# A change to a kernel

A Trainium2 kernel in raw Bass for eight cores. Each change is traced through the code before it is run; then its result is given, and at the end why.

## The inputs

From the reference program:

~~~python
kernel_name = 'mk_seq_postln_d1_jaxref_1024_7b060e'
def setup_inputs(seed: int = 0):
    np.random.seed(seed)
    _w = jnp.asarray
    def _L0_attn_setup():
        import jax, jax.numpy as jnp
        import numpy as np
        import math
        B, S, E, H = (2, 2048, 1024, 16)
        D = E // H
        WINDOW = 512
        EPS = 1e-05
        def _layernorm(x, gamma, beta):
            mu = jnp.mean(x, axis=-1, keepdims=True)
            var = jnp.var(x, axis=-1, keepdims=True)
            return (x - mu) * jax.lax.rsqrt(var + EPS) * gamma + beta
        key = jax.random.key(seed)
        ks = jax.random.split(key, 5)
        return {'x': jax.random.normal(ks[0], (B, S, E), jnp.float32), 'W_qkv': jax.random.normal(ks[1], (E, 3 * E), jnp.float32) * E ** (-0.5), 'b_qkv': jax.random.normal(ks[2], (3 * E,), jnp.float32) * 0.02, 'q_gamma': jnp.ones((D,), jnp.float32), 'q_beta': jnp.zeros((D,), jnp.float32), 'k_gamma': jnp.ones((D,), jnp.float32), 'k_beta': jnp.zeros((D,), jnp.float32), 'W_out': jax.random.normal(ks[3], (E, E), jnp.float32) * E ** (-0.5), 'b_out': jax.random.normal(ks[4], (E,), jnp.float32) * 0.02}
    _L0_attn_in = _L0_attn_setup()
    def _L0_ffn_setup():
        import jax, jax.numpy as jnp
        import numpy as np
        EPS_RMS = 1e-06
        EPS_ACT = 1e-05
        def simple_rms_norm(x):
            ms = jnp.mean(jnp.square(x), axis=-1, keepdims=True)
            return x * jax.lax.rsqrt(ms + EPS_RMS)
        def activation_quant(x):
            absmax = jnp.max(jnp.abs(jax.lax.stop_gradient(x)), axis=-1, keepdims=True)
            scale = 127.0 / jnp.clip(absmax, EPS_ACT, None)
            q = jnp.clip(jnp.round(x * scale), -128.0, 127.0) / scale
            return x + jax.lax.stop_gradient(q - x)
        key = jax.random.key(seed)
        k1, k2, k3 = jax.random.split(key, 3)
        B, S, D_IN, D_OUT = (8, 8192, 1024, 1024)
        x = jax.random.normal(k1, (B, S, D_IN), dtype=jnp.float32)
        w_int8 = jax.random.randint(k2, (D_OUT, D_IN), -128, 128, dtype=jnp.int32)
        weight_scale = jnp.float32(127.0 / 0.06)
        bias = jax.random.normal(k3, (D_OUT,), dtype=jnp.float32) * 0.01
        return {'x': x, 'w_int8': w_int8, 'weight_scale': weight_scale, 'bias': bias}
    _L0_ffn_in = _L0_ffn_setup()
    _d = {
        "L0_attn_x": _L0_attn_in["x"],
        "L0_attn_W_qkv": _L0_attn_in["W_qkv"],
        "L0_attn_b_qkv": _L0_attn_in["b_qkv"],
        "L0_attn_q_gamma": _L0_attn_in["q_gamma"],
        "L0_attn_q_beta": _L0_attn_in["q_beta"],
        "L0_attn_k_gamma": _L0_attn_in["k_gamma"],
        "L0_attn_k_beta": _L0_attn_in["k_beta"],
        "L0_attn_W_out": _L0_attn_in["W_out"],
        "L0_attn_b_out": _L0_attn_in["b_out"],
        "L0_ffn_w_int8": _L0_ffn_in["w_int8"],
        "L0_ffn_weight_scale": _L0_ffn_in["weight_scale"],
        "L0_ffn_bias": _L0_ffn_in["bias"],
    }
    _x0 = _d["L0_attn_x"]
    _d["L0_attn_x"] = jax.random.normal(jax.random.fold_in(jax.random.key(seed), 1), (8, 2048, 1024), dtype=_x0.dtype)
    del _x0
    return _d
~~~

## The kernel

This version passes the check below. Parts that the changes do not touch are left out, as marked.

~~~python
import numpy as np
import ml_dtypes
import contextlib
import math
import concourse.bass as bass
import concourse.mybir as mybir
from concourse.bass_utils import run_bass_kernel_spmd
F32 = mybir.dt.float32
BF16 = mybir.dt.bfloat16
I32 = mybir.dt.int32
AF = mybir.ActivationFunctionType
ALU = mybir.AluOpType
AX = mybir.AxisListType
BF16NP = ml_dtypes.bfloat16
S = 2048
E = 1024
H = 16
D = 64
NT = S // 128
NG = NT // 4
NP = NG * 8
ALPHA = 0.5
MAGIC = 12582912.0
DEN = 2.0 ** -60
NKEY = 63
FIRST, LAST = -4, 42
U_R4 = ([(4, 0, 0, 4)], "diag0")
U_R3 = ([(3, 0, 0, 4)], "far3")
U_R20 = ([(2, 0, 0, 3), (0, 384, 0, 1)], "far23")
U_R57 = ([(5, 0, 1, 3), (7, 384, 3, 1)], "diag03")
U_R16 = ([(1, 0, 0, 2), (6, 256, 2, 2)], "far1diag2")
U_R6 = ([(6, 256, 2, 2)], "diag2")
def units(g):
    return [U_R4, U_R57, U_R6] if g == 0 else [U_R4, U_R3, U_R20, U_R57, U_R16]
def base(p):
    return 3 * p if p < 8 else 24 + 5 * (p - 8)
def pv_units(s, j):
    out = []
    if 0 <= s < NP:
        out += [(s, i) for i in {3: [0, 1], 4: [2]}.get(j, [])]
    if 8 <= s - 1 < NP:
        out += [(s - 1, i) for i in {0: [3], 1: [4]}.get(j, [])]
    return out
def proj_tile(s):
    g, c = s // 8 - 1, s % 8
    return 4 * g + c - 1 if 1 <= c <= 4 and 0 <= g < NG else None
def ffn_tile(s):
    t = proj_tile(s - 4)
    return t
def chunk(s):
    return s + 4 if 0 <= s + 4 < NP else None
def v_unit(s):
    v = s + 4
    return (v // 8, v % 4, v % 8 // 4) if 0 <= v < NP else None
def build_nc():
    nc = bass.Bass("TRN2", target_bir_lowering=False)
    def dram(n, shape, dt_=F32):
        return nc.dram_tensor(n, shape, dt_, kind="ExternalInput").ap()
    d_x = dram("x", [S, E])
    d_xT = dram("xT", [NG, 128, 8, 512])
    d_wqk = dram("wqk", [8, 128, 8, 256])
    d_wv = dram("wv", [128, 8, E])
    d_wo = dram("wo", [128, 8, E])
    d_w8 = dram("w8", [128, 8, E], I32)
    d_cv = dram("cv", [128, 32])
    d_bo = dram("bo", [128, E])
    d_fb = dram("fb", [128, E])
    d_cb = dram("cb", [128, 896], BF16)
    d_pc = dram("pc", [128, 128])
    d_out = nc.dram_tensor("out", [S, E], F32, kind="ExternalOutput").ap()
    st = contextlib.ExitStack()
    with st:
        def sb(n, s, dt_):
            return st.enter_context(nc.sbuf_tensor(n, s, dt_)).ap()
        def ps(n, s, dt_):
            return st.enter_context(nc.psum_tensor(n, s, dt_)).ap()
        def sem(n):
            return st.enter_context(nc.semaphore(n))
        wqk = sb("wqk_s", [128, 8 * 8 * 256], BF16).rearrange("p (c k n) -> p c k n", k=8, n=256)
        wv = sb("wv_s", [128, 8 * E], BF16).rearrange("p (k n) -> p k n", n=E)
        wo = sb("wo_s", [128, 8 * E], BF16).rearrange("p (k n) -> p k n", n=E)
        wf = sb("wf_s", [128, 8 * E], BF16).rearrange("p (k n) -> p k n", n=E)
        xT = [sb("xT%d" % i, [128, 8 * 512], BF16).rearrange("p (k n) -> p k n", n=512)
              for i in range(2)]
# ... lines 85 to 89 left out
        xh_all = sb("xh", [128, 4 * E], F32)
        xh = [xh_all[:, i * E:(i + 1) * E] for i in range(4)]
        wst = [xh_all[:, i * 2048:(i + 1) * 2048] for i in range(2)]
# ... lines 93 to 103 left out
        bo = sb("bo_s", [128, E], BF16)
        fb = sb("fb_s", [128, E], BF16)
# ... lines 106 to 111 left out
        wmean = [sb("wmean%d" % i, [128, 32], F32) for i in range(2)]
        gmax = sb("gmax", [128, 8], F32)
        stats = [sb("stats%d" % i, [128, 32], F32) for i in range(4)]
        gq8, bq8, kap, eps5, eps6, lden = [hv[:, i:i + 1] for i in range(6)]
# ... lines 116 to 119 left out
        ov = [ps("ov%d" % i, [128, 512], F32) for i in range(2)]
        d0 = ps("d0", [128, 512], F32)
        d1 = ps("d1", [128, 512], F32)
        d1b = d1.bitcast(BF16)
        s_const = sem("const_in")
        s_wst = [sem("wst_in%d" % i) for i in range(2)]
        s_xT = [sem("xT_in%d" % i) for i in range(2)]
        s_wv, s_wo, s_w8, s_rep = sem("wv_in"), sem("wo_in"), sem("w8_in"), sem("rep_in")
        s_xh = [sem("xh_in%d" % i) for i in range(4)]
        s_o = [sem("out_done%d" % i) for i in range(4)]
        s_bmm = sem("bias_mm")
        s_z = sem("z_done")
        s_var = sem("var_done")
        s_gd = sem("guard_done")
        s_C = sem("shift_done")
        s_V = sem("v_done")
        s_S = sem("scores_done")
        s_pv = sem("pv_done")
        s_proj = sem("proj_done")
        s_q8T = sem("q8T_done")
        s_ffn = sem("ffn_done")
        s_dv = sem("dve_step")
        s_pre = sem("dve_prepared")
        s_cen = sem("w_centred")
        s_nq = sem("zq_read")
        s_nk = sem("zk_read")
        s_q8s = sem("q8s_ready")
        s_kp = sem("keys_ready")
        s_cr = sem("crep_ready")
        s_qp = sem("queries_ready")
        s_vev = sem("v_ready")
        s_at = sem("attn_ready")
        s_h = sem("h_ready")
        s_mv = sem("h_stats")
        s_mr = sem("h_shift")
        s_ms = sem("x1_ms")
# ... lines 156 to 166 left out
        s_rec = sem("rec_ready")
        s_r1 = sem("h_rstd")
        s_x1 = sem("x1_ready")
        s_r2 = sem("x1_rms")
        s_r3 = sem("y_rstd")
        s_pl = sem("pool_prepared")
        s_sq = sem("sq_ready")
        s_pm = sem("masked")
        s_bd = sem("bd_ready")
        s_xb = sem("xh_bias")
        s_xf = sem("x1_bias")
        def half(ap, h):
            return ap[:, h * 512:(h + 1) * 512]
        def both(ap, c0, c1):
            return ap.rearrange("p (h n) -> p h n", n=512)[:, :, c0:c1]
        def sync_program(e):
            e.dma_start(out=cv, in_=d_cv).then_inc(s_const, 16)
            e.dma_start(out=cb, in_=d_cb).then_inc(s_const, 16)
            e.dma_start(out=pc, in_=d_pc).then_inc(s_const, 16)
            for c in range(8):
                if c >= 2:
                    e.wait_ge(s_cen, c - 1)
                e.dma_start(out=wst[c % 2].rearrange("p (k n) -> p k n", n=256), in_=d_wqk[c]
                            ).then_inc(s_wst[c % 2], 16)
            for t in range(NT):
                if t < 4:
                    e.wait_ge(s_cen, 8)
                else:
                    e.wait_ge(s_out, t - 3)
                    e.dma_start(out=d_out[(t - 4) * 128:(t - 3) * 128, :], in_=xh[t % 4]
                                ).then_inc(s_o[t % 4], 16)
                    e.wait_ge(s_o[t % 4], 16 * (t // 4))
                e.dma_start(out=xh[t % 4], in_=d_x[t * 128:(t + 1) * 128, :]
                            ).then_inc(s_xh[t % 4], 16)
            for t in range(NT - 4, NT):
                e.wait_ge(s_out, t + 1)
                e.dma_start(out=d_out[t * 128:(t + 1) * 128, :], in_=xh[t % 4]
                            ).then_inc(s_o[t % 4], 16)
            for i in range(4):
                e.wait_ge(s_o[i], 16 * (NT // 4))
        def tensor_program(e):
            free = {}
            def take(bank):
                if bank in free:
                    e.wait_ge(*free[bank])
            def z(n, i):
                g, c = n // 8, n % 8
                take("d0")
                if i == 0:
                    e.wait_ge(s_xT[g % 2], 16 * (g // 2 + 1))
                    if g == 0:
                        e.wait_ge(s_cen, c + 1)
                for k in range(8):
                    m = e.matmul(d0, wqk[:, c, k, i * 128:(i + 1) * 128], xT[g % 2][:, k, :],
                                 start=(k == 0), stop=(k == 7))
                m.then_inc(s_z, 1)
                free["d0"] = (s_zb, 2 * n + i + 1)
            def var(n, i):
                take("d1")
                e.wait_ge(s_sq, 2 * n + i + 1)
                e.matmul(d1, blk, sq[i], start=True, stop=True).then_inc(s_var, 1)
                free["d1"] = (s_lnv, 2 * n + i + 1)
            def guard(n):
                take("d1")
                e.wait_ge(s_q8s, n + 1)
                e.wait_ge(s_bd, n + 1)
                for i in range(4):
                    m = e.matmul(d1[:, i * 128:(i + 1) * 128], q8s[:, i * 128:(i + 1) * 128],
                                 bd[:, i * 128:(i + 1) * 128], start=True, stop=True)
                m.then_inc(s_gd, 1)
                free["d1"] = (s_cr, n + 1)
            def shift(n):
                take("d1")
                for i in range(4):
                    m = e.matmul(d1[:, i * 128:(i + 1) * 128], crep[:, i * 128:(i + 1) * 128],
                                 id32, start=True, stop=True)
                m.then_inc(s_C, 1)
                free["d1"] = (s_qp, n + 1)
            def v(s):
                g, i, hf = v_unit(s)
                take("d0")
                if s == FIRST:
                    e.wait_ge(s_wv, 16)
                for k in range(8):
                    m = e.matmul(d0, xT[g % 2][:, k, i * 128:(i + 1) * 128], half(wv[:, k], hf),
                                 start=(k == 0), stop=(k == 7))
                m.then_inc(s_V, 1)
                free["d0"] = (s_vev, s + 5)
            def proj(t, hf):
                g, i = t // 4, t % 4
                take("d0")
                e.wait_ge(s_at, 8 * g + 8)
                for k in range(8):
                    m = e.matmul(d0, qa[g % 2][:, k, i * 128:(i + 1) * 128], half(wo[:, k], hf),
                                 start=(k == 0), stop=(k == 7))
                m.then_inc(s_proj, 1)
                free["d0"] = (s_h, 2 * t + hf + 1)
            def ffn(t, hf):
                take("d0")
                e.wait_ge(s_q8e, t + 1)
                if t == 0:
                    e.wait_ge(s_w8, 16)
                for k in range(8):
                    m = e.matmul(d0, q8T[t % 2][:, k * 128:(k + 1) * 128], half(wf[:, k], hf),
                                 start=(k == 0), stop=(k == 7))
                m.then_inc(s_ffn, 1)
                free["d0"] = (s_y, 2 * t + hf + 1)
            def q8_transposes(t):
                take("d1")
                e.wait_ge(s_q8, t + 1)
                for k in range(8):
                    m = e.transpose(d1b[:, k * 128:(k + 1) * 128],
                                    q8[t % 2][:, k * 128:(k + 1) * 128], ident)
                m.then_inc(s_q8T, 1)
                free["d1"] = (s_q8e, t + 1)
            def scores(p, u):
                g, c = p // 8, p % 8
                k = base(p) + u
                if u == 0:
                    e.wait_ge(s_qp, p + 1)
                if k >= 2:
                    e.wait_ge(s_exp, k - 1)
                for r, col, q0, nq in units(g)[u][0]:
                    slot = (4 * g - 4 + r) % 8
                    for h in range(2):
                        m = e.matmul(sc[k % 2][:, h * 512 + col:h * 512 + col + nq * 128],
                                     kT[64 * h:64 * h + 64, c, slot * 128:(slot + 1) * 128],
                                     qa[g % 2][64 * h:64 * h + 64, c, q0 * 128:(q0 + nq) * 128],
                                     start=True, stop=True)
                m.then_inc(s_S, 1)
            def pv(p, u):
                g, c = p // 8, p % 8
                k = base(p) + u
                if u == 0:
                    if p:
                        e.wait_ge(s_at, p)
                    e.wait_ge(s_vev, 8 * g + 4 * (c // 4) + 4)
                e.wait_ge(s_pm, k + 1)
                pieces = units(g)[u][0]
                last_u = len(units(g)) - 1
                for i, (r, col, q0, nq) in enumerate(pieces):
                    slot = (4 * g - 4 + r) % 8
                    for h in range(2):
                        m = e.matmul(ov[h][:, q0 * 128:(q0 + nq) * 128],
                                     vt[:, slot, c, 64 * h:64 * h + 128],
                                     pT[k % 4][:, h * 512 + col:h * 512 + col + nq * 128],
                                     start=(u == 0), stop=(u == last_u and i == len(pieces) - 1))
                m.then_inc(s_pv, 1)
            e.wait_ge(s_const, 48)
            e.matmul(d0[:, 0:16], pc, cv[:, 8:24], start=True, stop=True).then_inc(s_bmm, 1)
            free["d0"] = (s_pre, 2)
            for s in range(FIRST, LAST):
                n, vs = chunk(s), v_unit(s)
                tp, tf = proj_tile(s), ffn_tile(s)
                tq = proj_tile(s - 3)
                for j in range(5):
                    if 0 <= s < NP and j < len(units(s // 8)):
                        scores(s, j)
                    if n is not None and j < 2:
                        z(n, j)
                    if vs is not None and j == 2:
                        v(s)
                    if j >= 3 and tp is not None:
                        proj(tp, j - 3)
                    if j >= 3 and tf is not None:
                        ffn(tf, j - 3)
                    for p, u in pv_units(s, j):
                        pv(p, u)
                    if j == 0 and tq is not None:
                        q8_transposes(tq)
                    if n is not None and 1 <= j <= 2:
                        var(n, j - 1)
                    if j == 3 and chunk(s - 1) is not None:
                        guard(n - 1 if n is not None else NP - 1)
                    if j == 4 and chunk(s - 1) is not None:
                        e.wait_ge(s_cr, chunk(s - 1) + 1)
                        shift(chunk(s - 1))
                    if s == 4 and j >= 3:
                        take("d0")
                        e.wait_ge(s_wo, 16)
                        for k in range(8):
                            m = e.matmul(d0, bvr[:, k, :], half(wo[:, k], j - 3),
# ... lines 349 to 351 left out
        def vector_program(e):
            step = [0]
            def mark(i):
                step[0] += 1
                i.then_inc(s_dv, 1)
            def centre(c):
                w = wst[c % 2].rearrange("p (s u) -> p s u", u=64)
                wm = wmean[c % 2]
                e.wait_ge(s_wst[c % 2], 16 * (c // 2 + 1))
                mark(e.tensor_reduce(out=wm, in_=w, axis=AX.X, op=ALU.add))
                e.wait_ge(s_dv, step[0])
                mark(e.tensor_single_scalar(out=wm, in_=wm, scalar=1.0 / 64, op=ALU.mult))
                e.wait_ge(s_dv, step[0])
                e.tensor_tensor(
                    out=wqk[:, c].rearrange("p k (s u) -> p (k s) u", u=64), in0=w,
                    in1=wm.rearrange("p (s u) -> p s u", u=1).broadcast_to([128, 32, 64]),
                    op=ALU.subtract).then_inc(s_cen, 1)
            def scale_q(n):
                e.wait_ge(s_rstd, n + 1)
                e.tensor_mul(nrm, zb[0], half(lnv, 0)).then_inc(s_nq, 1)
            def queries(n):
                g, c = n // 8, n % 8
                e.wait_ge(s_nq, n + 1)
                if n:
                    e.wait_ge(s_gd, n)
                e.tensor_scalar(out=q8s, in0=nrm, scalar1=gq8, scalar2=bq8,
                                op0=ALU.mult, op1=ALU.add).then_inc(s_q8s, 1)
                e.wait_ge(s_q8s, n + 1)
                if g >= 2:
# ... lines 381 to 383 left out
            def keys(n):
                g, c = n // 8, n % 8
                e.wait_ge(s_q8s, n + 1)
                e.tensor_mul(nrm, zb[1], half(lnv, 1)).then_inc(s_nk, 1)
                e.wait_ge(s_nk, n + 1)
                if n >= 16:
                    e.wait_ge(s_S, base(n - 7))
                slot = (4 * g) % 8
                e.tensor_scalar(out=kT[:, c, slot * 128:(slot + 4) * 128], in0=nrm,
                                scalar1=ALPHA, scalar2=None, op0=ALU.add).then_inc(s_kp, 1)
            def guard_max(n):
                dv = d1.rearrange("p (s u) -> p s u", u=64)
                e.wait_ge(s_gd, n + 1)
                if n < 8:
                    mark(e.tensor_reduce(out=gmax[:, 0:2], in_=dv[:, 0:2, 0:1], axis=AX.X,
                                         op=ALU.max, negate=True))
                    mark(e.tensor_reduce(out=gmax[:, 2:8], in_=dv[:, 2:8, 0:NKEY], axis=AX.X,
                                         op=ALU.max, negate=True))
                else:
                    mark(e.tensor_reduce(out=gmax, in_=dv[:, :, 0:NKEY], axis=AX.X, op=ALU.max,
                                         negate=True))
                e.wait_ge(s_dv, step[0])
                if n:
                    e.wait_ge(s_C, n)
                else:
                    e.wait_ge(s_pre, 2)
                e.tensor_tensor(
                    out=crep.rearrange("p (s u) -> p s u", u=64),
                    in0=dv[:, :, 63:64].broadcast_to([128, 8, 64]),
                    in1=gmax.rearrange("p (s u) -> p s u", u=1).broadcast_to([128, 8, 64]),
                    op=ALU.add).then_inc(s_cr, 1)
            def shift_queries(n):
                q = qa[n // 8 % 2][:, n % 8, :]
                e.wait_ge(s_C, n + 1)
                e.tensor_add(q, d1, q).then_inc(s_qp, 1)
            def v_evict(s):
                g, i, hf = v_unit(s)
                e.wait_ge(s_V, s + 5)
                dst = vt[:, (4 * g + i) % 8, 4 * hf:4 * hf + 4, :].rearrange(
                    "p c (s u) -> p c s u", u=64)
                e.tensor_copy(out=dst[:, :, 0:3:2, :],
                              in_=d0.rearrange("p (c s u) -> p c s u", s=2, u=64)
                              ).then_inc(s_vev, 1)
            def attn_out(p):
                g, c = p // 8, p % 8
                e.wait_ge(s_rec, p + 1)
                for h in range(2):
                    r = slice(64 * h, 64 * h + 64)
                    m = e.tensor_mul(qa[g % 2][r, c, :], ov[h][r, :], rec[r, :])
                    if h == 0:
                        mark(m)
                    else:
                        m.then_inc(s_at, 1)
            def h_evict(t, hf):
                L = stats[t % 4]
                e.wait_ge(s_proj, 2 * t + hf + 1)
                if hf == 0:
                    e.wait_ge(s_xb, t + 1)
                h = half(xh[t % 4], hf)
                e.tensor_add(h, d0, h).then_inc(s_h, 1)
                e.wait_ge(s_h, 2 * t + hf + 1)
                mark(e.bn_stats(out=L[:, 6 * hf:6 * hf + 6], in_=h))
                if hf == 1:
                    e.wait_ge(s_dv, step[0])
                    e.bn_aggr(out=L[:, 12:14], in_=L[:, 0:12]).then_inc(s_mv, 1)
            def first_norm(t):
                L, x1 = stats[t % 4], xh[t % 4]
                e.wait_ge(s_r1, t + 1)
                e.tensor_scalar(out=L[:, 23:24], in0=L[:, 12:13], scalar1=L[:, 14:15],
                                scalar2=-1.0, op0=ALU.mult, op1=ALU.mult).then_inc(s_mr, 1)
                e.tensor_scalar(out=L[:, 15:16], in0=L[:, 13:14], scalar1=L[:, 14:15],
                                scalar2=L[:, 14:15], op0=ALU.mult, op1=ALU.mult
                                ).then_inc(s_ms, 1)
                e.wait_ge(s_x1, t + 1)
                mark(e.tensor_reduce(out=L[:, 17:18], in_=x1, axis=AX.X, op=ALU.max,
                                     apply_absolute_value=True))
            def quant_scales(t):
                L = stats[t % 4]
                e.wait_ge(s_r2, t + 1)
                e.wait_ge(s_dv, step[0])
                mark(e.tensor_scalar(out=L[:, 18:19], in0=L[:, 17:18], scalar1=L[:, 16:17],
                                     scalar2=1e-5, op0=ALU.mult, op1=ALU.max))
                e.wait_ge(s_dv, step[0])
                mark(e.reciprocal(out=L[:, 19:20], in_=L[:, 18:19]))
                mark(e.tensor_scalar(out=L[:, 21:22], in0=L[:, 18:19], scalar1=wsr,
                                     scalar2=1.0 / 127, op0=ALU.mult, op1=ALU.mult))
                e.wait_ge(s_dv, step[0] - 1)
                mark(e.tensor_scalar(out=L[:, 20:21], in0=L[:, 19:20], scalar1=L[:, 16:17],
                                     scalar2=127.0, op0=ALU.mult, op1=ALU.mult))
            def quantise(t):
                L, x1 = stats[t % 4], xh[t % 4]
                e.wait_ge(s_dv, step[0])
                if t:
                    e.wait_ge(s_q8, t)
                if t >= 2:
                    e.wait_ge(s_q8T, t - 1)
                for hf in range(2):
                    e.wait_ge(s_dv, step[0])
                    mark(e.tensor_scalar(out=qtmp, in0=half(x1, hf), scalar1=L[:, 20:21],
                                         scalar2=MAGIC, op0=ALU.mult, op1=ALU.add))
                    e.wait_ge(s_dv, step[0])
                    m = e.tensor_scalar(out=half(q8[t % 2], hf), in0=qtmp, scalar1=MAGIC,
                                        scalar2=None, op0=ALU.subtract)
                    if hf == 0:
                        mark(m)
                    else:
                        m.then_inc(s_q8, 1)
            def q8T_evict(t):
                e.wait_ge(s_q8T, t + 1)
                if t >= 2:
                    e.wait_ge(s_ffn, 2 * (t - 1))
                e.tensor_copy(out=q8T[t % 2], in_=d1b).then_inc(s_q8e, 1)
            def y_evict(t, hf):
                L = stats[t % 4]
# ... lines 498 to 501 left out
                e.scalar_tensor_tensor(out=y, in0=d0, scalar=L[:, 21:22], in1=y,
                                       op0=ALU.mult, op1=ALU.add).then_inc(s_y, 1)
                e.wait_ge(s_y, 2 * t + hf + 1)
                mark(e.bn_stats(out=L[:, 6 * hf:6 * hf + 6], in_=y))
                if hf == 1:
                    e.wait_ge(s_dv, step[0])
                    e.bn_aggr(out=L[:, 12:14], in_=L[:, 0:12]).then_inc(s_mv2, 1)
            def second_norm(t):
                L, y = stats[t % 4], xh[t % 4]
                e.wait_ge(s_r3, t + 1)
                e.tensor_scalar(out=y, in0=y, scalar1=L[:, 12:13], scalar2=L[:, 14:15],
                                op0=ALU.subtract, op1=ALU.mult).then_inc(s_out, 1)
            mark(e.memset(eps5, 1e-5))
            mark(e.memset(eps6, 1e-6))
# ... lines 516 to 519 left out
            mark(e.scalar_tensor_tensor(out=kap, in0=gk, scalar=-ALPHA, in1=cv[:, 3:4],
                                        op0=ALU.mult, op1=ALU.add))
            e.wait_ge(s_dv, step[0])
            mark(e.tensor_scalar(out=hv[:, 6:8], in0=cv[:, 5:7], scalar1=gk, scalar2=None,
                                 op0=ALU.mult))
            e.tensor_scalar(out=hv[:, 8:10], in0=cv[:, 5:7], scalar1=kap, scalar2=None,
                            op0=ALU.mult).then_inc(s_pre, 1)
            e.wait_ge(s_bmm, 1)
            e.tensor_copy(out=bqk, in_=d0[:, 0:16]).then_inc(s_pre, 1)
            centre(0)
            centre(1)
            for s in range(FIRST, LAST):
                n = chunk(s)
                m1, m2 = chunk(s - 1), chunk(s - 2)
                tp, tf = proj_tile(s), ffn_tile(s)
                tb, tq, to = proj_tile(s - 1), proj_tile(s - 3), ffn_tile(s - 1)
                if m1 is not None:
                    scale_q(m1)
                if m2 is not None:
                    shift_queries(m2)
                if m1 is not None:
                    queries(m1)
                    keys(m1)
                if tq is not None:
                    q8T_evict(tq)
                if s + 6 < 8:
                    centre(s + 6)
                if tb is not None:
                    first_norm(tb)
                if to is not None:
                    second_norm(to)
                if v_unit(s) is not None:
                    v_evict(s)
                if 0 <= s - 1 < NP:
                    attn_out(s - 1)
                if tb is not None:
                    quant_scales(tb)
                for hf in range(2):
                    if tp is not None:
                        h_evict(tp, hf)
                    if tf is not None:
                        y_evict(tf, hf)
                    if s == 4:
                        if hf == 0:
                            e.wait_ge(s_rep, 32)
                        e.wait_ge(s_bmm, 2 + hf)
                        e.tensor_add(half(bo, hf), d0, half(bo, hf)).then_inc(s_bo, 1)
                    if hf == 0 and m1 is not None:
                        guard_max(m1)
                if tb is not None:
                    quantise(tb)
                if s == -1:
                    e.tensor_copy(out=bvr, in_=cv[:, 24:32].rearrange("p (k u) -> p k u", u=1)
                                  .broadcast_to([128, 8, 128])).then_inc(s_pre, 1)
        def scalar_program(e):
            step = [0]
            def mark(i):
                step[0] += 1
                i.then_inc(s_ac, 1)
            def z_evict(n, i):
                e.wait_ge(s_z, 2 * n + i + 1)
                if n:
                    e.wait_ge(s_nk if i else s_nq, n)
                else:
                    e.wait_ge(s_pre, 2)
                col = 8 * i + n % 8
                e.activation(out=zb[i], in_=d0, func=AF.Identity, bias=bqk[:, col:col + 1]
                             ).then_inc(s_zb, 1)
            def ln_var(n, i):
                e.wait_ge(s_var, 2 * n + i + 1)
                e.activation(out=half(lnv, i), in_=d1, func=AF.Ln, bias=eps5).then_inc(s_lnv, 1)
            def exp_unit(p, u):
                k = base(p) + u
                e.wait_ge(s_S, k + 1)
                if k >= 4:
                    e.wait_ge(s_pv, k - 3)
                if units(p // 8)[u] is U_R6:
                    e.activation(out=both(pT[k % 4], 256, 512), in_=both(sc[k % 2], 256, 512),
                                 func=AF.Exp).then_inc(s_exp, 1)
                else:
                    e.activation(out=pT[k % 4], in_=sc[k % 2], func=AF.Exp).then_inc(s_exp, 1)
            def denominators(p):
                e.wait_ge(s_pv, base(p + 1))
                if p:
                    e.wait_ge(s_at, p)
                mark(e.activation(out=rec[0:64, :], in_=ov[0][64:128, :], func=AF.Ln,
                                  scale=DEN))
                mark(e.activation(out=rec[64:128, :], in_=ov[1][0:64, :], func=AF.Ln,
                                  scale=DEN))
                e.wait_ge(s_ac, step[0])
                e.activation(out=rec, in_=rec, func=AF.Exp, bias=lden, scale=-1.0).then_inc(s_rec, 1)
            def rstd(L, c_in, c_out, eps, ready):
                mark(e.activation(out=L[:, 22:23], in_=L[:, c_in:c_in + 1], func=AF.Ln, bias=eps))
                e.wait_ge(s_ac, step[0])
                e.activation(out=L[:, c_out:c_out + 1], in_=L[:, 22:23], func=AF.Exp, scale=-0.5
                             ).then_inc(ready, 1)
            def first_norm(t):
                L, x1 = stats[t % 4], xh[t % 4]
                e.wait_ge(s_mr, t + 1)
                e.activation(out=x1, in_=x1, func=AF.Identity, bias=L[:, 23:24],
                             scale=L[:, 14:15]).then_inc(s_x1, 1)
            for s in range(FIRST, LAST):
                n = chunk(s)
                tb, to = proj_tile(s - 1), ffn_tile(s - 1)
                if 0 <= s < NP:
                    exp_unit(s, 0)
                if tb is not None:
                    e.wait_ge(s_mv, tb + 1)
                    rstd(stats[tb % 4], 13, 14, eps5, s_r1)
                if to is not None:
                    e.wait_ge(s_mv2, to + 1)
                    rstd(stats[to % 4], 13, 14, eps5, s_r3)
                if n is not None:
                    z_evict(n, 0)
                if tb is not None:
                    first_norm(tb)
                if 0 <= s < NP:
                    exp_unit(s, 1)
                if n is not None:
                    z_evict(n, 1)
                    ln_var(n, 0)
                if 0 <= s - 1 < NP:
                    denominators(s - 1)
                if 0 <= s < NP:
                    exp_unit(s, 2)
                if n is not None:
                    ln_var(n, 1)
                if tb is not None:
                    e.wait_ge(s_ms, tb + 1)
                    rstd(stats[tb % 4], 15, 16, eps6, s_r2)
                if 8 <= s < NP:
                    exp_unit(s, 3)
                if n is not None:
                    e.wait_ge(s_lnv, 2 * n + 2)
                    e.activation(out=lnv, in_=lnv, func=AF.Exp, scale=-0.5).then_inc(s_rstd, 1)
                if 8 <= s < NP:
                    exp_unit(s, 4)
        def gpsimd_program(e):
            def square(n, i):
                e.wait_ge(s_zb, 2 * n + i + 1)
                if n:
                    e.wait_ge(s_var, 2 * n + i - 1)
                e.tensor_mul(sq[i], zb[i], zb[i]).then_inc(s_sq, 1)
            def mask(p, u):
                k = base(p) + u
                t = pT[k % 4]
                how = units(p // 8)[u][1]
                far, diag = masks[:, 0:128], masks[:, 256:384]
                e.wait_ge(s_exp, k + 1)
                def on(c0, c1, m):
                    w = c1 - c0
                    mb = m.rearrange("p (h n) -> p h n", h=1).broadcast_to([128, 2, w])
                    return e.tensor_mul(both(t, c0, c1), both(t, c0, c1), mb)
                if how == "diag0":
                    m = on(0, 128, diag)
                elif how == "far3":
                    m = on(384, 512, far)
                elif how == "far23":
                    m = on(256, 512, masks[:, 0:256])
                elif how == "far1diag2":
                    m = on(128, 384, masks[:, 128:384])
                elif how == "diag2":
                    m = on(256, 384, diag)
                else:
                    on(0, 128, diag)
                    m = on(384, 512, diag)
                m.then_inc(s_pm, 1)
            def guard_keys(n):
                g, c = n // 8, n % 8
                e.wait_ge(s_kp, n + 1)
                if n:
                    e.wait_ge(s_gd, n)
                src = kT[:, c, :].rearrange("p (i n) -> p i n", n=128)
                at = [((4 * g + i - 1) % 8 if g or i else 0) for i in range(4)]
                for h in range(2):
                    dst = bd.rearrange("p (i n) -> p i n", n=128)[:, :, 64 * h:64 * h + NKEY]
                    for i0, i1 in [(0, 1), (1, 4)]:
                        m = e.tensor_scalar(out=dst[:, i0:i1, :],
                                            in0=src[:, at[i0]:at[i0] + i1 - i0, 0:NKEY],
                                            scalar1=gkh[h], scalar2=kaph[h],
                                            op0=ALU.mult, op1=ALU.add)
                m.then_inc(s_bd, 1)
            def add_bias(t, row, ready):
                e.tensor_add(xh[t % 4], xh[t % 4], row).then_inc(ready, 1)
            e.dma_start(out=xT[0], in_=d_xT[0]).then_inc(s_xT[0], 16)
            e.dma_start(out=wv, in_=d_wv).then_inc(s_wv, 16)
            e.dma_start(out=xT[1], in_=d_xT[1]).then_inc(s_xT[1], 16)
            e.dma_start(out=bo, in_=d_bo).then_inc(s_rep, 16)
            e.dma_start(out=fb, in_=d_fb).then_inc(s_rep, 16)
            e.dma_start(out=wo, in_=d_wo).then_inc(s_wo, 16)
            e.dma_start(out=wf, in_=d_w8).then_inc(s_w8, 16)
            e.memset(vt[:, :, :, 64:128], 1.0)
            e.wait_ge(s_pre, 1)
            for h in range(2):
                col = bd.rearrange("p (i n) -> p i n", n=128)[:, :, 64 * h + 63:64 * h + 64]
                m = e.tensor_copy(out=col, in_=kaph[h].rearrange("p (i u) -> p i u", u=1)
                                  .broadcast_to([128, 4, 1]))
            m.then_inc(s_pl, 1)
            e.wait_ge(s_pl, 1)
            for s in range(FIRST, LAST):
                n, m1 = chunk(s), chunk(s - 1)
                tx, tg = proj_tile(s + 1), proj_tile(s - 2)
                if s >= 4 and s % 8 == 4 and s // 8 + 2 < NG:
                    g = s // 8 + 2
                    e.wait_ge(s_V, 8 * (g - 2) + 8)
                    e.wait_ge(s_z, 16 * (g - 2) + 16)
                    e.dma_start(out=xT[g % 2], in_=d_xT[g]).then_inc(s_xT[g % 2], 16)
                for j in range(5):
                    if n is not None and 1 <= j <= 2:
                        square(n, j - 1)
                    if j == 2 and m1 is not None:
                        guard_keys(m1)
                    if 0 <= s < NP and j < len(units(s // 8)):
                        mask(s, j)
                    if j == 3 and tx is not None:
                        if tx == 0:
                            e.wait_ge(s_bo, 2)
                        e.wait_ge(s_xh[tx % 4], 16 * (tx // 4 + 1))
                        add_bias(tx, bo, s_xb)
                    if j == 3 and tg is not None:
                        if tg == 0:
                            e.wait_ge(s_rep, 32)
                        e.wait_ge(s_q8, tg + 1)
                        add_bias(tg, fb, s_xf)
        with nc.Block() as block:
            @block.sync
            def _(e):
                sync_program(e)
            @block.tensor
            def _(e):
                tensor_program(e)
            @block.vector
            def _(e):
                vector_program(e)
            @block.scalar
            def _(e):
                scalar_program(e)
            @block.gpsimd
            def _(e):
                gpsimd_program(e)
    return nc
def constants():
    i = np.arange(128)
    far = (i[:, None] > i[None, :]).astype(np.float32)
    diag = (i[:, None] <= i[None, :]).astype(np.float32)
    eye = np.eye(128, dtype=np.float32)
    blk = (i[:, None] // 64 == i[None, :] // 64).astype(np.float32) / 64
    cb = np.concatenate([eye, eye / 32, blk, far, far, diag, diag], axis=1).astype(BF16NP)
    return cb, eye - blk
def kernel(L0_attn_x, L0_attn_W_qkv, L0_attn_b_qkv, L0_attn_q_gamma,
# ... lines 770 to 777 left out
    for i, a in enumerate([L0_attn_q_gamma, L0_attn_q_beta, L0_attn_k_gamma, L0_attn_k_beta]):
        cv[:, i] = np.tile(np.asarray(a, np.float32), 2)
# ... lines 780 to 783 left out
    def by_partition(a):
        return np.ascontiguousarray(a.reshape(8, 128, E).transpose(1, 0, 2))
    com = {
# ... lines 787 to 793 left out
        "bo": np.tile(np.asarray(L0_attn_b_out, np.float32), (128, 1)),
        "fb": np.tile(np.asarray(L0_ffn_bias, np.float32), (128, 1)),
# ... lines 796 to 804 left out
~~~

## The check

Each version is built for the chip and then run in the instruction-level simulator with its race detector on. The run must end, and the outputs must be finite and agree with the reference within bounds. A version can fail by a data race, a semaphore race, a deadlock, NaN or inf, wrong values, a read of memory that it has not written, or a refusal by the build. The simulator fills memory that was never written with NaN and refuses most reads of bytes that still belong to an earlier tile. The race detector takes semaphore waits and drains, with what follows from them, as order. Queue order serves between TensorE's matmuls and transposes, except in the row-tile case below; on another engine it does not order a compute instruction's write after an earlier compute instruction's read, whatever the distance. It also counts as data races, when nothing orders them, two engines on one PSUM bank and 32-partition quadrant, reads included; two matmuls from different row tiles of one tiling mode into one bank and quadrant; and two Pool instructions in which different Q7 cores both read or both write the same 16 partitions, the cores being counted from each operand's start partition. A wait on an engine's compute instruction covers its earlier compute instructions. Most reads of SBUF or PSUM bytes last written under another tensor's name are refused, padding included.

## Change 1, to the kernel above

~~~diff
--- before.py
+++ after.py
@@ -23,7 +23,7 @@
 MAGIC = 12582912.0
 DEN = 2.0 ** -60
 NKEY = 63
-FIRST, LAST = -4, 42
+FIRST, LAST = -3, 42
 U_R4 = ([(4, 0, 0, 4)], "diag0")
 U_R3 = ([(3, 0, 0, 4)], "far3")
 U_R20 = ([(2, 0, 0, 3), (0, 384, 0, 1)], "far23")
@@ -48,10 +48,10 @@
     t = proj_tile(s - 4)
     return t
 def chunk(s):
-    return s + 4 if 0 <= s + 4 < NP else None
-def v_unit(s):
-    v = s + 4
-    return (v // 8, v % 4, v % 8 // 4) if 0 <= v < NP else None
+    return s + 3 if 0 <= s + 3 < NP else None
+def v_units(s):
+    return [(v, v // 8, v % 4, v % 8 // 4)
+            for v in {-3: [], -2: [0, 1], -1: [2, 3]}.get(s, [s + 4]) if v < NP]
 def build_nc():
     nc = bass.Bass("TRN2", target_bir_lowering=False)
     def dram(n, shape, dt_=F32):
@@ -124,7 +124,8 @@
         s_const = sem("const_in")
         s_wst = [sem("wst_in%d" % i) for i in range(2)]
         s_xT = [sem("xT_in%d" % i) for i in range(2)]
-        s_wv, s_wo, s_w8, s_rep = sem("wv_in"), sem("wo_in"), sem("w8_in"), sem("rep_in")
+        s_wv = [sem("wv_in%d" % i) for i in range(2)]
+        s_wo, s_w8, s_rep = sem("wo_in"), sem("w8_in"), sem("rep_in")
         s_xh = [sem("xh_in%d" % i) for i in range(4)]
         s_o = [sem("out_done%d" % i) for i in range(4)]
         s_bmm = sem("bias_mm")
@@ -140,6 +141,7 @@
         s_ffn = sem("ffn_done")
         s_dv = sem("dve_step")
         s_pre = sem("dve_prepared")
+        s_wm = sem("w_mean")
         s_cen = sem("w_centred")
         s_nq = sem("zq_read")
         s_nk = sem("zk_read")
@@ -170,6 +172,7 @@
         s_r2 = sem("x1_rms")
         s_r3 = sem("y_rstd")
         s_pl = sem("pool_prepared")
+        s_cen2 = sem("w_centred_second_half")
         s_sq = sem("sq_ready")
         s_pm = sem("masked")
         s_bd = sem("bd_ready")
@@ -186,11 +189,13 @@
             for c in range(8):
                 if c >= 2:
                     e.wait_ge(s_cen, c - 1)
+                    e.wait_ge(s_cen2, c - 1)
                 e.dma_start(out=wst[c % 2].rearrange("p (k n) -> p k n", n=256), in_=d_wqk[c]
                             ).then_inc(s_wst[c % 2], 16)
             for t in range(NT):
                 if t < 4:
                     e.wait_ge(s_cen, 8)
+                    e.wait_ge(s_cen2, 8)
                 else:
                     e.wait_ge(s_out, t - 3)
                     e.dma_start(out=d_out[(t - 4) * 128:(t - 3) * 128, :], in_=xh[t % 4]
@@ -216,6 +221,7 @@
                     e.wait_ge(s_xT[g % 2], 16 * (g // 2 + 1))
                     if g == 0:
                         e.wait_ge(s_cen, c + 1)
+                        e.wait_ge(s_cen2, c + 1)
                 for k in range(8):
                     m = e.matmul(d0, wqk[:, c, k, i * 128:(i + 1) * 128], xT[g % 2][:, k, :],
                                  start=(k == 0), stop=(k == 7))
@@ -242,16 +248,17 @@
                                  id32, start=True, stop=True)
                 m.then_inc(s_C, 1)
                 free["d1"] = (s_qp, n + 1)
-            def v(s):
-                g, i, hf = v_unit(s)
+            def v(u, g, i, hf):
                 take("d0")
-                if s == FIRST:
-                    e.wait_ge(s_wv, 16)
+                if u % 8 == 0:
+                    e.wait_ge(s_xT[g % 2], 16 * (g // 2 + 1))
+                if u % 4 == 0 and g == 0:
+                    e.wait_ge(s_wv[hf], 16)
                 for k in range(8):
                     m = e.matmul(d0, xT[g % 2][:, k, i * 128:(i + 1) * 128], half(wv[:, k], hf),
                                  start=(k == 0), stop=(k == 7))
                 m.then_inc(s_V, 1)
-                free["d0"] = (s_vev, s + 5)
+                free["d0"] = (s_vev, u + 1)
             def proj(t, hf):
                 g, i = t // 4, t % 4
                 take("d0")
@@ -316,7 +323,7 @@
             e.matmul(d0[:, 0:16], pc, cv[:, 8:24], start=True, stop=True).then_inc(s_bmm, 1)
             free["d0"] = (s_pre, 2)
             for s in range(FIRST, LAST):
-                n, vs = chunk(s), v_unit(s)
+                n = chunk(s)
                 tp, tf = proj_tile(s), ffn_tile(s)
                 tq = proj_tile(s - 3)
                 for j in range(5):
@@ -324,8 +331,9 @@
                         scores(s, j)
                     if n is not None and j < 2:
                         z(n, j)
-                    if vs is not None and j == 2:
-                        v(s)
+                    if j == 2:
+                        for vu in v_units(s):
+                            v(*vu)
                     if j >= 3 and tp is not None:
                         proj(tp, j - 3)
                     if j >= 3 and tf is not None:
@@ -358,14 +366,17 @@
                 w = wst[c % 2].rearrange("p (s u) -> p s u", u=64)
                 wm = wmean[c % 2]
                 e.wait_ge(s_wst[c % 2], 16 * (c // 2 + 1))
+                if c >= 2:
+                    e.wait_ge(s_cen2, c - 1)
                 mark(e.tensor_reduce(out=wm, in_=w, axis=AX.X, op=ALU.add))
                 e.wait_ge(s_dv, step[0])
-                mark(e.tensor_single_scalar(out=wm, in_=wm, scalar=1.0 / 64, op=ALU.mult))
-                e.wait_ge(s_dv, step[0])
+                e.tensor_single_scalar(out=wm, in_=wm, scalar=1.0 / 64, op=ALU.mult
+                                       ).then_inc(s_wm, 1)
+                e.wait_ge(s_wm, c + 1)
                 e.tensor_tensor(
-                    out=wqk[:, c].rearrange("p k (s u) -> p (k s) u", u=64), in0=w,
-                    in1=wm.rearrange("p (s u) -> p s u", u=1).broadcast_to([128, 32, 64]),
-                    op=ALU.subtract).then_inc(s_cen, 1)
+                    out=wqk[:, c, 0:4].rearrange("p k (s u) -> p (k s) u", u=64),
+                    in0=w[:, 0:16], in1=wm[:, 0:16].rearrange("p (s u) -> p s u", u=1)
+                    .broadcast_to([128, 16, 64]), op=ALU.subtract).then_inc(s_cen, 1)
             def scale_q(n):
                 e.wait_ge(s_rstd, n + 1)
                 e.tensor_mul(nrm, zb[0], half(lnv, 0)).then_inc(s_nq, 1)
@@ -416,9 +427,8 @@
                 q = qa[n // 8 % 2][:, n % 8, :]
                 e.wait_ge(s_C, n + 1)
                 e.tensor_add(q, d1, q).then_inc(s_qp, 1)
-            def v_evict(s):
-                g, i, hf = v_unit(s)
-                e.wait_ge(s_V, s + 5)
+            def v_evict(u, g, i, hf):
+                e.wait_ge(s_V, u + 1)
                 dst = vt[:, (4 * g + i) % 8, 4 * hf:4 * hf + 4, :].rearrange(
                     "p c (s u) -> p c s u", u=64)
                 e.tensor_copy(out=dst[:, :, 0:3:2, :],
@@ -447,13 +457,15 @@
                     e.wait_ge(s_dv, step[0])
                     e.bn_aggr(out=L[:, 12:14], in_=L[:, 0:12]).then_inc(s_mv, 1)
             def first_norm(t):
-                L, x1 = stats[t % 4], xh[t % 4]
+                L = stats[t % 4]
                 e.wait_ge(s_r1, t + 1)
                 e.tensor_scalar(out=L[:, 23:24], in0=L[:, 12:13], scalar1=L[:, 14:15],
                                 scalar2=-1.0, op0=ALU.mult, op1=ALU.mult).then_inc(s_mr, 1)
                 e.tensor_scalar(out=L[:, 15:16], in0=L[:, 13:14], scalar1=L[:, 14:15],
                                 scalar2=L[:, 14:15], op0=ALU.mult, op1=ALU.mult
                                 ).then_inc(s_ms, 1)
+            def abs_max(t):
+                L, x1 = stats[t % 4], xh[t % 4]
                 e.wait_ge(s_x1, t + 1)
                 mark(e.tensor_reduce(out=L[:, 17:18], in_=x1, axis=AX.X, op=ALU.max,
                                      apply_absolute_value=True))
@@ -527,12 +539,11 @@
             e.wait_ge(s_bmm, 1)
             e.tensor_copy(out=bqk, in_=d0[:, 0:16]).then_inc(s_pre, 1)
             centre(0)
-            centre(1)
             for s in range(FIRST, LAST):
-                n = chunk(s)
                 m1, m2 = chunk(s - 1), chunk(s - 2)
                 tp, tf = proj_tile(s), ffn_tile(s)
-                tb, tq, to = proj_tile(s - 1), proj_tile(s - 3), ffn_tile(s - 1)
+                tb, tc, tq, to = (proj_tile(s - 1), proj_tile(s - 2), proj_tile(s - 3),
+                                  ffn_tile(s - 1))
                 if m1 is not None:
                     scale_q(m1)
                 if m2 is not None:
@@ -542,18 +553,19 @@
                     keys(m1)
                 if tq is not None:
                     q8T_evict(tq)
-                if s + 6 < 8:
-                    centre(s + 6)
-                if tb is not None:
-                    first_norm(tb)
+                if s + 4 < 8:
+                    centre(s + 4)
+                if tc is not None:
+                    quant_scales(tc)
+                    quantise(tc)
                 if to is not None:
                     second_norm(to)
-                if v_unit(s) is not None:
-                    v_evict(s)
+                for vu in v_units(s):
+                    v_evict(*vu)
                 if 0 <= s - 1 < NP:
                     attn_out(s - 1)
                 if tb is not None:
-                    quant_scales(tb)
+                    first_norm(tb)
                 for hf in range(2):
                     if tp is not None:
                         h_evict(tp, hf)
@@ -567,7 +579,7 @@
                     if hf == 0 and m1 is not None:
                         guard_max(m1)
                 if tb is not None:
-                    quantise(tb)
+                    abs_max(tb)
                 if s == -1:
                     e.tensor_copy(out=bvr, in_=cv[:, 24:32].rearrange("p (k u) -> p k u", u=1)
                                   .broadcast_to([128, 8, 128])).then_inc(s_pre, 1)
@@ -623,43 +635,51 @@
                 tb, to = proj_tile(s - 1), ffn_tile(s - 1)
                 if 0 <= s < NP:
                     exp_unit(s, 0)
-                if tb is not None:
-                    e.wait_ge(s_mv, tb + 1)
-                    rstd(stats[tb % 4], 13, 14, eps5, s_r1)
+                if n is not None:
+                    z_evict(n, 0)
                 if to is not None:
                     e.wait_ge(s_mv2, to + 1)
                     rstd(stats[to % 4], 13, 14, eps5, s_r3)
-                if n is not None:
-                    z_evict(n, 0)
-                if tb is not None:
-                    first_norm(tb)
                 if 0 <= s < NP:
                     exp_unit(s, 1)
                 if n is not None:
                     z_evict(n, 1)
                     ln_var(n, 0)
+                if tb is not None:
+                    e.wait_ge(s_mv, tb + 1)
+                    rstd(stats[tb % 4], 13, 14, eps5, s_r1)
                 if 0 <= s - 1 < NP:
                     denominators(s - 1)
                 if 0 <= s < NP:
                     exp_unit(s, 2)
                 if n is not None:
                     ln_var(n, 1)
-                if tb is not None:
-                    e.wait_ge(s_ms, tb + 1)
-                    rstd(stats[tb % 4], 15, 16, eps6, s_r2)
                 if 8 <= s < NP:
                     exp_unit(s, 3)
                 if n is not None:
                     e.wait_ge(s_lnv, 2 * n + 2)
                     e.activation(out=lnv, in_=lnv, func=AF.Exp, scale=-0.5).then_inc(s_rstd, 1)
+                if tb is not None:
+                    first_norm(tb)
                 if 8 <= s < NP:
                     exp_unit(s, 4)
+                if tb is not None:
+                    e.wait_ge(s_ms, tb + 1)
+                    rstd(stats[tb % 4], 15, 16, eps6, s_r2)
         def gpsimd_program(e):
             def square(n, i):
                 e.wait_ge(s_zb, 2 * n + i + 1)
                 if n:
                     e.wait_ge(s_var, 2 * n + i - 1)
                 e.tensor_mul(sq[i], zb[i], zb[i]).then_inc(s_sq, 1)
+            def centre(c):
+                w = wst[c % 2].rearrange("p (s u) -> p s u", u=64)
+                wm = wmean[c % 2]
+                e.wait_ge(s_wm, c + 1)
+                e.tensor_tensor(
+                    out=wqk[:, c, 4:8].rearrange("p k (s u) -> p (k s) u", u=64),
+                    in0=w[:, 16:32], in1=wm[:, 16:32].rearrange("p (s u) -> p s u", u=1)
+                    .broadcast_to([128, 16, 64]), op=ALU.subtract).then_inc(s_cen2, 1)
             def mask(p, u):
                 k = base(p) + u
                 t = pT[k % 4]
@@ -702,12 +722,6 @@
             def add_bias(t, row, ready):
                 e.tensor_add(xh[t % 4], xh[t % 4], row).then_inc(ready, 1)
             e.dma_start(out=xT[0], in_=d_xT[0]).then_inc(s_xT[0], 16)
-            e.dma_start(out=wv, in_=d_wv).then_inc(s_wv, 16)
-            e.dma_start(out=xT[1], in_=d_xT[1]).then_inc(s_xT[1], 16)
-            e.dma_start(out=bo, in_=d_bo).then_inc(s_rep, 16)
-            e.dma_start(out=fb, in_=d_fb).then_inc(s_rep, 16)
-            e.dma_start(out=wo, in_=d_wo).then_inc(s_wo, 16)
-            e.dma_start(out=wf, in_=d_w8).then_inc(s_w8, 16)
             e.memset(vt[:, :, :, 64:128], 1.0)
             e.wait_ge(s_pre, 1)
             for h in range(2):
@@ -716,10 +730,21 @@
                                   .broadcast_to([128, 4, 1]))
             m.then_inc(s_pl, 1)
             e.wait_ge(s_pl, 1)
+            centre(0)
             for s in range(FIRST, LAST):
                 n, m1 = chunk(s), chunk(s - 1)
+                if s == -3:
+                    e.dma_start(out=wv[:, :, 0:512], in_=d_wv[:, :, 0:512]).then_inc(s_wv[0], 16)
+                if s == -1:
+                    e.dma_start(out=wv[:, :, 512:E], in_=d_wv[:, :, 512:E]).then_inc(s_wv[1], 16)
+                    e.dma_start(out=xT[1], in_=d_xT[1]).then_inc(s_xT[1], 16)
+                if s == 1:
+                    e.dma_start(out=bo, in_=d_bo).then_inc(s_rep, 16)
+                    e.dma_start(out=fb, in_=d_fb).then_inc(s_rep, 16)
+                    e.dma_start(out=wo, in_=d_wo).then_inc(s_wo, 16)
+                    e.dma_start(out=wf, in_=d_w8).then_inc(s_w8, 16)
                 tx, tg = proj_tile(s + 1), proj_tile(s - 2)
-                if s >= 4 and s % 8 == 4 and s // 8 + 2 < NG:
+                if s >= 5 and s % 8 == 5 and s // 8 + 2 < NG:
                     g = s // 8 + 2
                     e.wait_ge(s_V, 8 * (g - 2) + 8)
                     e.wait_ge(s_z, 16 * (g - 2) + 16)
@@ -727,6 +752,8 @@
                 for j in range(5):
                     if n is not None and 1 <= j <= 2:
                         square(n, j - 1)
+                    if j == 1 and s + 4 < 8:
+                        centre(s + 4)
                     if j == 2 and m1 is not None:
                         guard_keys(m1)
                     if 0 <= s < NP and j < len(units(s // 8)):
~~~

### Trace

1. The diff in order.
- Constants: `FIRST` -4 to -3. `chunk(s)` is now s+3. `v_units(s)` gives [], [0,1], [2,3], then [s+4].
- Semaphores: `s_wv` becomes a pair; `s_wm` and `s_cen2` are new.
- Sync: both `s_cen` and `s_cen2` gate the `wst` and first `xh` loads.
- Tensor: `z` waits on both; `v` takes (u,g,i,hf) and waits on `s_xT` and `s_wv[hf]`.
- Vector: `centre` writes only `wqk[:, c, 0:4]`; `abs_max` is split from `first_norm`; `quant_scales` and `quantise` move to the next step (`tc`).
- Scalar: both `rstd` calls for tb and `first_norm` move later.
- Pool: new `centre` writes `wqk[:, c, 4:8]`; weight DMAs are issued inside the loop; the `xT` reload moves to s%8==5.

2. Centring. Row index in `w` is k*4 + n/64, so k 4..7 is rows 16..31, matching `w[:, 16:32]` and `wm[:, 16:32]`. The Pool op is an SBUF tensor_tensor starting at partition 0, with no PSUM operand. The halves of `wqk` are disjoint. Pool reads `wm` after `e.wait_ge(s_wm, c + 1)`, counted by the in-place scaling, one increment per c.
Could c=2 overwrite `wmean[0]` while Pool reads it? Vector has `e.wait_ge(s_cen2, c - 1)`, which is 1, so Pool's centre(0) is done. Vector's own earlier read of `wm` is ordered through `s_cen`, the sync wait, the DMA and `s_wst`. The `wst` overwrite waits on both counts, and `xh` waits on 8 of each.

3. Startup cycle check. Pool: `s_pre` 1, then centre(0) needs `s_wm` 1, supplied by vector's pre-loop `centre(0)`. At s=-3 tensor z(0) needs `s_cen` 1 and `s_cen2` 1, both supplied. Pool j=1: square(0,0), then centre(1), whose `s_wm` 2 comes from vector `centre(s + 4)` at s=-3, where m1=chunk(-4) is None. At s=-2 vector runs scale_q(0), queries(0), keys(0), centre(2); the DMA for c=2 needs counts 1 and 1. z(n) runs at s=n-3 and centre(n) at s=n-4. The last is centre(7) at s=3, needing `s_cen2`>=6 from Pool's s=1. There is no circle.

4. V units. Order remains 0..31, so `s_V` and `s_vev` at u+1 agree. v(0) at s=-2 waits `s_wv[0]`, issued by Pool at s=-3; v(4) at s=0 waits `s_wv[1]`, issued at s=-1. Two units in one step share d0, but v(1) takes (s_vev,1), which vector gives by evicting v(0) first.
pv(0,0) at s=0 needs `s_vev` 4; units 2 and 3 run at s=-1.
Does v(8), at s=4, now precede z(8), at s=5, and read `xT[1]` unguarded? The line `if u % 8 == 0:` waits `s_xT[1]` 16. For u=16 at s=12 it is `s_xT[0]` 32.

5. xT reload: at s=5 it waits `s_V` 8 (unit 7, s=3) and `s_z` 16 (z(7), s=4); at s=13 `s_V` 16 (s=11) and `s_z` 32 (z(15), s=12). s=21 gives g=4, not below NG. All reads of the old buffer precede the DMA.

6. Overwriting `vt`. Units 16..19 at s=12..15 write slots 0..3 for c 0..3, last read by pv(11,3) and pv(11,4) at step 12, j=0 and 1. v(16) is at j=2, and `v_evict` waits its `s_V`, which covers those earlier TensorE instructions. Hence keeping s+4 here retains the order. hf=1 has unit 20 at s=16 against pv(15) there, also at j 0 and 1.

7. Query pipeline. guard(n) and shift(n) run at tensor step n-2, shift_queries(n) at vector step n-1, scores(n) at step n with `s_qp` n+1. The last: guard(31) at s=29, where n is None and NP-1 is right; shift_queries(31) at 30; scores at 31. Keys n=16 at vector step 14 wait `s_S` base(9), met at step 8. The wait protecting `qa` for g>=2 is left out; group g-2's projections end at step 8g-4, before queries(8g) at 8g-2, so that unseen wait has less to hold than before, and no guess at it is made.

8. Moved norm, middle step s=10 (tp=1, tb=0). Scalar: z_evict(13,1) needs keys(12), earlier in vector's step; ln_var; rstd(0) needs `s_mv` from step 9; then denominators(9). Vector: attn_out(9) waits `s_rec`; first_norm(0) then has `s_r1`. Scalar first_norm waits `s_mr`, before exp_unit(10,4). Does vector's route to `s_mr` need that exponent? Its waits lead to v(14) at j=2, pv(9,4) at j=1 and denominators(9), none using exp(10,4). abs_max(0) waits `s_x1`, issued after exp_unit(10,3), whose scores need only exp(10,1). The second `rstd` waits `s_ms`, already given. No cycle appears.

9. Next step, s=11: tc=0. quant_scales waits `s_r2` and `s_dv` step[0], covering `L[:, 17:18]`. quantise(0) then signals `s_q8`; Pool's add_bias(tg=0) at j=3 of the same step waits for it, so the x1 reads by abs_max and quantise precede the in-place write. q8_transposes(0) is at s=12, ffn(0) at s=13. Both halves of `qtmp` have `s_dv` waits, and the next tile has `s_q8` t. `q8[t%2]` waits `s_q8T` t-1, whose transposes ran at least a step earlier.

10. Same-engine overwrites of stats. `L[:, 22:23]` is read by the `s_r1` Exp and rewritten before `s_r2`; vector waits `s_r1`, then gives `s_ms`, which scalar awaits. `L[:, 12:14]` is rewritten by the second bn_aggr after `s_r2`, itself after `s_ms`. Scalar's `L[:, 14:15]` read goes through `s_x1` before r3 rewrites it. y_evict's first lines are left out.

11. Late loads and tail. `bo`, `fb`, `wo`, `wf` are issued at s=1; vector waits `s_rep` 32 and tensor `s_wo` 16 at s=4, ffn waits `s_w8`. These casting DMAs stay on Pool, as the Trainium skill's DMA page requires of a cast. Tile 15: proj 36, quantise 38, transposes 39, ffn 40, second_norm 41, inside LAST=42.

12. Nothing fails in the printed lines. The riskiest new access is Pool's read of `wmean` and `wst`, reused every other c; `e.wait_ge(s_cen2, c - 1)` in vector and sync closes it. The forecast is a pass, with the remaining doubt in the omitted lines and the long wait chains.

Verdict before the run: it passes the check (chance of passing: 90 in 100).

### Result

The version passed the check. It also gave the right result on a Trainium2 chip.

## Why change 1 passed

A near version failed with a data race:

~~~text
RaceCondition: Single-core race (core 0)
READ(xT1) without proper synchronization with prior op WRITE(xT1) that updates xT_in1 to 16, but this READ only waited on xT_in1 >= 0. The prior op is SDMA packets on SWDGE queue 0 (qPoolDynamic) engines 0,1,2,3,4,5,6,7,8,9,10,11,12,13,14,15 (#3 on engine 0).
Prior Instruction I-6684 :  PL DMACopy out=[dt.bfloat16@xT1_set:[[4096, 128], [1, 4096]]] in=[dt.float32@xT_set+524288:[[4096, 128], [1, 4096]]] queue=qPoolDynamic mode=Copy oob_is_err=True cce_op=AluOpType.bypass single_packet=False ant_dge_precooked=False  update:S[xT_in1]+=16
[cut]
~~~

From that version to this one:

~~~diff
--- before.py
+++ after.py
@@ -251,4 +251,6 @@
             def v(u, g, i, hf):
                 take("d0")
+                if u % 8 == 0:
+                    e.wait_ge(s_xT[g % 2], 16 * (g // 2 + 1))
                 if u % 4 == 0 and g == 0:
                     e.wait_ge(s_wv[hf], 16)
~~~

The place most easily broken is TensorE's first read of a newly loaded `xT` buffer. With `chunk` at s+3 and V units still at s+4, `v` for u=8 runs at s=4, j=2, while `z(8, 0)`, which carries its own `s_xT` wait, runs only at s=5. The version that passes keeps this right inside `v`: `if u % 8 == 0:` then `e.wait_ge(s_xT[g % 2], 16 * (g // 2 + 1))`. That asks 16 on `s_xT[1]` at u=8, 32 on `s_xT[0]` at u=16 and 32 on `s_xT[1]` at u=24. At u=0 it repeats what `z(0, 0)` at s=-3 already waited for.

Before the change both indices were s+4, so `z(8, 0)` at j=0 of step 4 waited ahead of the V matmuls at j=2.

The near version lacks exactly those two lines. Its message names the DMA whose source offset 524288 is group 1 (128 × 4096 elements) and a READ of `xT1` that waited only for `xT_in1 >= 0`. The line that names the reader is cut; in the near version only unit 8's matmuls, at s=4, read `xT[1]` before the wait in `z(8, 0)`, so they are the reader. The rule comes from the Trainium skill's DMA page: only the full increment of 16 shows that the data has landed.

The trace in hindsight. Step 4 decided it: it asked whether v(8) at s=4 reads `xT[1]` ahead of z(8) at s=5, and closed that with the `u % 8` line, the very line the near version lacks. Step 12 ranked Pool's `wmean` reads as riskier.

One false step: step 6 says slots 0..3 were "last read by pv(11,3) and pv(11,4)". Unit 3 is `U_R57`, which for group 1 reads slots 5 and 7; the last reader of slots 0..3 is pv(11,4), slot 1, at step 12, j=1. The order claimed still holds.

Steps 7 and 10 touched left-out lines in `queries` and `y_evict` and said so; the simulator pass and the right chip result settle those doubts for this version's run.

To carry over. When a change shifts one of two readers of a DMA-filled buffer to another step, find which reader now comes first in the engine's program and check that it, for each refill, waits for that DMA's full semaphore count.
